# A change to a kernel

A Trainium2 kernel in raw Bass. Each change is traced through the code before it is run; then its result is given, and at the end why.

## The inputs

From the reference program:

~~~python
kernel_name = 'mk_adj_ffn_d4_adj_256_5ec9c3'
~~~

The reference program's inputs, by name, type and shape:

~~~text
x: float32 [1024, 256]
adj: int32 [1024, 1024]
L0_gnn_neigh: float32 [1024, 256]
L0_gnn_edge_emb: float32 [100000, 32]
L0_gnn_Wx1: float32 [256, 32]
L0_gnn_bx1: float32 [32]
L0_gnn_Wx2: float32 [32, 32]
L0_gnn_bx2: float32 [32]
L0_gnn_Wn1: float32 [256, 32]
L0_gnn_bn1: float32 [32]
L0_gnn_Wn2: float32 [32, 32]
L0_gnn_bn2: float32 [32]
L0_gnn_We: float32 [32, 32]
L0_gnn_be: float32 [32]
L0_gnn_Wv: float32 [256, 128]
L0_gnn_bv: float32 [128]
L0_gnn_Wfe: float32 [32, 128]
L0_gnn_bfe: float32 [128]
L0_gnn_Wfx: float32 [256, 128]
L0_gnn_bfx: float32 [128]
L0_ffn_gate_w: float32 [256, 16]
L0_ffn_gate_b: float32 [16]
L0_ffn_w1: float32 [16, 256, 512]
L0_ffn_b1: float32 [16, 512]
L0_ffn_w2: float32 [16, 512, 256]
L0_ffn_b2: float32 [16, 256]
L0_ffn_gamma: float32 [256]
L0_ffn_beta: float32 [256]
L1_gnn_W: float32 [256, 256]
L1_gnn_a_src: float32 [4, 64]
L1_gnn_a_dst: float32 [4, 64]
L1_ffn_gate_w: float32 [256, 8]
L1_ffn_gate_b: float32 [8]
L1_ffn_W1: float32 [8, 256, 512]
L1_ffn_b1: float32 [8, 512]
L1_ffn_W2: float32 [8, 512, 256]
L1_ffn_b2: float32 [8, 256]
L2_gnn_w1: float32 [256, 256]
L2_gnn_w2: float32 [256, 256]
L2_gnn_w3: float32 [256, 256]
L2_gnn_bias: float32 [256]
L2_ffn_Wr: float32 [256, 8]
L2_ffn_W1s: float32 [256, 1024]
L2_ffn_b1s: float32 [1024]
L2_ffn_W2s: float32 [1024, 256]
L2_ffn_b2s: float32 [256]
L2_ffn_W1p: float32 [8, 256, 1024]
L2_ffn_b1p: float32 [8, 1024]
L2_ffn_W2p: float32 [8, 1024, 256]
L2_ffn_b2p: float32 [8, 256]
L3_gnn_W: float32 [256, 256]
L3_gnn_a: float32 [512, 1]
L3_gnn_wtrans: float32 [512, 256]
L3_ffn_gate_w: float32 [256, 16]
L3_ffn_gate_b: float32 [16]
L3_ffn_w1: float32 [16, 256, 512]
L3_ffn_w2: float32 [16, 256, 512]
L3_ffn_w3: float32 [16, 512, 256]
~~~

## The kernel

This version passes the check below. Parts that the changes do not touch are left out, as marked.

~~~python
import concourse.bass as bass
from concourse import mybir
from contextlib import ExitStack
P = 128
N = 1024
NT = N // P
D = 256
DC = D // P
EPS = 1e-5
MASKED = -1e30
UN_NARROW, UN_WIDE = 4, 2
HEAD = 2
def build(nc, A, out):
# ... lines 14 to 25 left out
    with top:
        def keep(name, shape, dt=F32):
            return top.enter_context(nc.sbuf_tensor(name, shape, dt))
# ... lines 29 to 32 left out
        ident = keep("ident", [P, P])
# ... lines 34 to 46 left out
        more = keep("more", [1, 1], I32)
        table = keep("table", [P, 32 + UN_NARROW], U32)
        dest = keep("dest", [P, 32], U32)
        own = keep("own", [P, 32])
# ... lines 51 to 56 left out
        class Phase:
            def __init__(self, name, side="left"):
                self.name, self.side, self.ctx = name, side, ExitStack()
            def __enter__(self):
                return self
            def sb(self, name, shape, dt=F32):
                return self.ctx.enter_context(nc.sbuf_tensor(f"{self.name}_{name}", shape, dt, side=self.side))
            def ps(self, name, shape, dt=F32):
                return self.ctx.enter_context(nc.psum_tensor(f"{self.name}_{name}", shape, dt))
            def sem(self, name):
                sems.append(nc.alloc_semaphore(f"{self.name}_{name}"))
                return sems[-1]
# ... lines 69 to 116 left out
        class RowNorm:
            def __init__(self, ph, tp):
                self.tp = tp
                self.linked, self.raised = ph.sem("norm_linked"), ph.sem("norm_raised")
                self.var_ready, self.rstd_ready = ph.sem("norm_var"), ph.sem("norm_rstd")
                self.xn_ready, self.turned, self.xnT_ready = ph.sem("norm_xn"), ph.sem("norm_turned"), ph.sem("norm_xnT")
# ... lines 123 to 137 left out
            def turn(self, pe, t):
                n = len(self.tp)
                pe.wait_ge(self.xn_ready, t + 1)
                if t >= n:
                    pe.wait_ge(self.xnT_ready, t - n + 1)
                for c in range(DC):
                    ins = nc.tensor.transpose(self.tp[t % n][:, c, :], xn[:, t, c * P:(c + 1) * P], ident[:, :])
                ins.then_inc(self.turned, 1)
# ... lines 146 to 149 left out
        class Front(RowNorm):
            def __init__(self, ph, E, gw_name, gb_name, tp, psl, batches=None, raised_here=(NT - 1,)):
                super().__init__(ph, tp)
                self.raised_here, self.links = raised_here, 0
                self.batches = batches or [[t] for t in range(NT)]
                self.E, self.gw_name, self.gb_name = E, gw_name, gb_name
                self.psl = psl
                self.gw = ph.sb("front_gw", [P, DC, E])
                self.gb = ph.sb("front_gb", [P, E]) if gb_name else None
                self.loaded = ph.sem("front_loaded")
                self.summed, self.ranked, self.stored = ph.sem("front_summed"), ph.sem("front_ranked"), ph.sem("front_stored")
                self.ALL = 32 if gb_name else 16
            def load(self, sp):
                sp.dma_start(self.gw[:, :, :], A[self.gw_name].rearrange("(c p) n -> p c n", p=P)).then_inc(self.loaded, 16)
                if self.gb_name:
                    sp.dma_start(self.gb[:, :], A[self.gb_name].unsqueeze(0).to_broadcast([P, self.E]))\
                        .then_inc(self.loaded, 16)
# ... lines 167 to 202 left out
            def copy(self, dve, k):
                first, n = self.batches[k][0], len(self.batches[k])
                q = slice(first, first + n)
                dve.wait_ge(self.summed, k + 1)
                if k == 0:
                    dve.wait_ge(self.loaded, self.ALL)
# ... lines 209 to 222 left out
        class WeightedSum:
            def __init__(self, ph, room):
                K = 2
                self.K = K
                self.yg = [room[t % len(room)][:, t // len(room) * K * D:(t // len(room) + 1) * K * D]
                           .rearrange("p (k d) -> p k d", d=D) for t in range(NT)]
                self.loaded = [ph.sem(f"y_loaded{t}") for t in range(NT)]
                self.ready = ph.sem("sum_ready")
            def load(self, sp):
                y_v = y_rows[0:self.K * N, :].rearrange("(k t p) d -> p t k d", p=P, t=NT)
                for t in range(NT):
                    sp.dma_start(self.yg[t], y_v[:, t, :, :]).then_inc(self.loaded[t], 16)
            def add(self, dve, link, t, acc, base):
                dve.wait_ge(self.loaded[t], 16)
                link(nc.vector.scalar_tensor_tensor(out=acc, in0=self.yg[t][:, 0, :], scalar=wts[:, 0, t:t + 1],
                                                    in1=base, op0=ALU.mult, op1=ALU.add))
                nc.vector.scalar_tensor_tensor(out=acc, in0=self.yg[t][:, 1, :], scalar=wts[:, 1, t:t + 1],
                                               in1=acc, op0=ALU.mult, op1=ALU.add).then_inc(self.ready, 1)
        class LastLayer:
            base, arena = x, None
# ... lines 243 to 246 left out
            def sync(self, sp):
                o_v = out.rearrange("(t p) d -> p t d", p=P)
                for t in range(NT):
                    sp.wait_ge(self.sums.ready, t + 1)
# ... lines 251 to 264 left out
        class Handover:
            base, arena = x, None
# ... lines 267 to 272 left out
            def rows(self, dve, link):
                for t in range(NT + 1):
                    if t < NT:
                        self.sums.add(dve, link, t, x[:, t, :], x[:, t, :])
                        dve.wait_ge(self.sums.ready, t + 1)
# ... lines 278 to 283 left out
        def constants_gpsimd(pool, iota_i, iota_pi, made):
# ... lines 285 to 288 left out
            link(nc.gpsimd.affine_select(out=ident[:, :], in_=ident[:, :], compare_op=ALU.not_equal, fill=1.0,
                                         base=0, pattern=[[-1, P]], channel_multiplier=1))
            link(nc.gpsimd.memset(before_b[:, :], 1.0))
            link(nc.gpsimd.affine_select(out=before_b[:, :], in_=before_b[:, :], compare_op=ALU.is_gt, fill=0.0,
                                         base=0, pattern=[[1, P]], channel_multiplier=-1))
# ... lines 294 to 315 left out
        def attention(block, ph, heads, slope, lowest, rows, rest, values, width, finish,
# ... lines 317 to 321 left out
            pT = [ph.sb(f"pT{n}", [P, NT, P]) for n in range(2)]
            small = ph.sb("small", [P, 4, units])
            gm, bent, b1, b2 = (small[:, n, :] for n in range(4))
# ... lines 325 to 328 left out
            sloped, shifted, turned = ph.sem("sloped"), ph.sem("shifted"), ph.sem("turned")
# ... lines 330 to 335 left out
            def _(dve):
# ... lines 337 to 346 left out
                def shift(u):
                    dve.wait_ge(sloped, u + 1)
                    if u >= 2:
                        dve.wait_ge(turned, 2 * (u - 1))
# ... lines 351 to 371 left out
            def _(pool):
                link = linker(pool, pool_done)
                for u in range(units):
# ... lines 375 to 379 left out
                    nc.gpsimd.tensor_tensor(b2[:, c], b1[:, c], rest[:, c], ALU.subtract).then_inc(biased, 1)
# ... lines 381 to 385 left out
            def _(act):
# ... lines 387 to 392 left out
                def exp_of(u):
                    for hf in range(2):
                        act.wait_ge(turned, 2 * u + hf + 1)
# ... lines 396 to 416 left out
            def _(pe):
                if "tensor" in extra:
                    extra["tensor"](pe)
                def turn(u):
                    pe.wait_ge(shifted, u + 1)
                    for hf in range(2):
                        if u >= deep:
                            pe.wait_ge(exped, 2 * (u - deep) + hf + 1)
                        for c in range(hf * NT // 2, (hf + 1) * NT // 2):
                            ins = nc.tensor.transpose(tp[u % deep][:, c, :], lm[u % 2][:, c * P:(c + 1) * P],
                                                      ident[:, :])
                        ins.then_inc(turned, 1)
                def weigh(u):
                    k, part = divmod(u, group)
# ... lines 431 to 453 left out
        def attend(block, ph, front, heads, slope, lowest, rows, rest, values, width, finish, scores, done, free=0,
                   settle=None, more=(), group=1, behind=4):
# ... lines 456 to 553 left out
        def graph0(gate_of):
            HID, OUT, ED = 32, 128, 32
            with Phase("g0") as ph:
# ... lines 557 to 562 left out
                with Phase("p0") as pp:
# ... lines 564 to 610 left out
                    def _(sp):
                        sp.dma_start(x[:, :, :], A["x"].rearrange("(t p) d -> p t d", p=P)).then_inc(x_loaded, 16)
# ... lines 613 to 617 left out
                        for t in range(NT):
                            sp.dma_start(adj[:, t, :], A["adj"][t * P:(t + 1) * P, :]).then_inc(adj_loaded[t], 16)
# ... lines 620 to 771 left out
        class BeforeGraph1(Handover):
            H, DH, SLOPE = 4, 64, 0.2
            base = xn
            def __init__(self, ph):
                H, DH = self.H, self.DH
                self.rest = ph.sb("rest", [P, NT, H])
                self.dst = ph.sb("dst", [P, H, N])
                self.V = ph.sb("V", [P, NT, H, DH + 1])
                self.w = ph.sb("w", [P, DC, D])
                self.wr = ph.sb("wr", [P, DC, D])
                self.a = ph.sb("a", [P, DC, 2])
                self.a_parted, self.parted = ph.sb("a_parted", [P, DC, 2, 2]), ph.sem("parted")
                self.wa = ph.sb("wa", [P, DC, H])
                self.wab = ph.sb("wab", [P, DC, H, P])
                self.weights_loaded, self.post_loaded = ph.sem("weights_loaded"), ph.sem("post_loaded")
                self.shifted = ph.sem("shifted")
                self.folded, self.spread = ph.sem("folded"), ph.sem("spread")
                self.columns, self.valued = ph.sem("columns"), ph.sem("valued")
                self.columns_kept, self.values_kept = ph.sem("columns_kept"), ph.sem("values_kept")
# ... lines 791 to 801 left out
            def prefetch(self, sp):
                sp.dma_start(self.w[:, :, :], A["L1_gnn_WT"].rearrange("(c p) n -> p c n", p=P)).then_inc(self.weights_loaded, 16)
                sp.dma_start(self.wr[:, :, :], A["L1_gnn_W"].rearrange("(c p) n -> p c n", p=P)).then_inc(self.weights_loaded, 16)
                sp.dma_start(self.a[:, :, :].rearrange("p c k -> p (c k)"), A["L1_gnn_aT"]).then_inc(self.weights_loaded, 16)
                for dst, name in ((self.gamma, "L0_ffn_gamma"), (self.beta, "L0_ffn_beta")):
                    sp.dma_start(dst[:, :], A[name].unsqueeze(0).to_broadcast([P, D])).then_inc(self.post_loaded, 16)
# ... lines 808 to 822 left out
            def tensor(self, pe):
# ... lines 824 to 832 left out
                pe.wait_ge(self.sums.ready, 1)
# ... lines 834 to 841 left out
            def project(self, pe, t):
                H = self.H
# ... lines 844 to 851 left out
                ins.then_inc(self.columns, 1)
# ... lines 853 to 860 left out
            def scalar(self, act):
                H, DH, SLOPE = self.H, self.DH, self.SLOPE
                nc.scalar.activation(spent[:, :], power[:, 0, :], ACT.Exp)
                def keep(t):
                    act.wait_ge(self.columns, t + 1)
                    nc.scalar.activation(self.dst[:, :, t * P:(t + 1) * P], self.pd[t % 2][:, :, :], ACT.Copy)\
                        .then_inc(self.columns_kept, 1)
                    act.wait_ge(self.valued, t + 1)
                    nc.scalar.activation(self.rest[:, t, :], self.pv[t % 2][:, D:D + H], ACT.Copy, scale=1.0 - SLOPE)
                    nc.scalar.activation(self.V[:, t, :, 0:DH], self.pv[t % 2][:, 0:D].rearrange("p (h d) -> p h d", h=H),
                                         ACT.Copy).then_inc(self.values_kept, 1)
# ... lines 872 to 876 left out
            def vector_idle(self, dve):
                H, DH = self.H, self.DH
# ... lines 879 to 881 left out
                for k in range(2):
                    part = slice(k * DH, (k + 1) * DH)
# ... lines 884 to 886 left out
            def vector(self, dve):
# ... lines 888 to 892 left out
                def summed(t):
                    z = self.z[:, t, :]
                    self.sums.add(dve, link, t, z, xn[:, t, 0:D])
                    dve.wait_ge(self.sums.ready, t + 1)
# ... lines 897 to 921 left out
        def graph1(before, gate_of):
            H, DH, SLOPE = before.H, before.DH, before.SLOPE
            rest, dst, V = before.rest, before.dst, before.V
            with Phase("g1") as ph:
                r, part = ph.sb("r", [P, NT, H, 1]), [ph.sb(f"part{n}", [P, H, DH]) for n in range(2)]
# ... lines 927 to 938 left out
        class BeforeGraph2(Handover):
            KINDS, AHEAD = 3, 1
            def __init__(self, ph):
                KINDS, size = self.KINDS, NT * self.KINDS * D
                self.arena = ph.sb("arena", [P, size], F32R)[:, :]
                self.high = ph.sb("high", [P, NT, KINDS, D], F32R)
                self.low = self.arena.rearrange("p (t v d) -> p t v d", t=NT, v=KINDS)
                self.w, self.bias = ph.sb("w", [P, DC, KINDS, D]), ph.sb("bias", [P, D])
                self.adjT = [ph.sb(f"adjT{n}", [P, NT, P], I32) for n in range(2)]
                self.mask = [ph.sb(f"mask{n}", [P, KINDS, NT, P], F32R) for n in range(2)]
                self.pso = [ph.ps(f"pso{n}", [P, D]) for n in range(2)]
                self.loaded, self.masked = ph.sem("loaded"), ph.sem("masked")
                self.adjT_loaded = [ph.sem(f"adjT_loaded{n}") for n in range(2)]
                self.multiplied, self.rounded, self.split = ph.sem("multiplied"), ph.sem("rounded"), ph.sem("split")
# ... lines 953 to 956 left out
            def prefetch(self, sp):
                for v in range(self.KINDS):
                    sp.dma_start(self.w[:, :, v, :], A[f"L2_gnn_w{v + 1}"].rearrange("(c p) n -> p c n", p=P))\
                        .then_inc(self.loaded, 16)
                sp.dma_start(self.bias[:, :], A["L2_gnn_bias"].unsqueeze(0).to_broadcast([P, D])).then_inc(self.loaded, 16)
# ... lines 962 to 980 left out
            def tensor(self, pe):
                pe.wait_ge(self.loaded, 16 * (self.KINDS + 1))
# ... lines 983 to 1004 left out
            def scalar(self, act):
                for t in range(NT + 1):
                    if t < NT:
                        self.norm.place(act, t)
                    if t >= 1:
                        act.wait_ge(self.multiplied, t)
                        pair, last = self.psh[(t - 1) % 2]
                        nc.scalar.activation(self.high[:, t - 1, 0:2, :], pair, ACT.Copy)
                        nc.scalar.activation(self.high[:, t - 1, 2:3, :], last, ACT.Copy).then_inc(self.rounded, 1)
# ... lines 1014 to 1017 left out
            def vector(self, dve):
                link = linker(dve, self.linked)
                def lower(t):
                    dve.wait_ge(self.rounded, t + 1)
                    pair, last = self.psh[t % 2]
# ... lines 1023 to 1025 left out
                for t in range(NT + 3):
                    if 1 <= t <= NT:
                        self.norm.norm(dve, t - 1)
                    if t < NT:
                        self.sums.add(dve, link, t, x[:, t, :], x[:, t, :])
                        dve.wait_ge(self.sums.ready, t + 1)
# ... lines 1032 to 1034 left out
        def graph2(before, gate_of, own_weights):
            first = before.AHEAD
            with Phase("g2") as ph:
# ... lines 1038 to 1040 left out
                masked, summed, added, biased = ph.sem("masked"), ph.sem("summed"), ph.sem("added"), ph.sem("biased")
                vd, own_loaded = ph.sem("vd"), ph.sem("own_loaded")
# ... lines 1043 to 1045 left out
                def _(sp):
                    for t in range(2, NT):
# ... lines 1048 to 1050 left out
                        if t == 3:
                            front.load(sp)
                            for buf, src in own_weights:
                                sp.dma_start(buf, src).then_inc(own_loaded, 16)
                    front.store(sp)
                @block.tensor
                def _(pe):
                    for t in range(NT):
                        if t >= 2:
                            pe.wait_ge(masked, t - 1)
                            pe.wait_ge(added, t - 1)
                        if t >= first:
                            for c in range(NT):
                                ins = before.product(t, c)
                            ins.then_inc(summed, 1)
# ... lines 1066 to 1081 left out
                def _(dve):
# ... lines 1083 to 1086 left out
                    for t in range(NT):
                        if t >= 1 and t + 1 < NT:
                            dve.wait_ge(adjT_loaded[(t + 1) % 2], 16 * ((t + 1) // 2))
                            if t > first:
                                dve.wait_ge(summed, t - first)
# ... lines 1092 to 1096 left out
                        if t >= first:
                            dve.wait_ge(summed, t + 1 - first)
                        nc.vector.tensor_tensor(x[:, t, :], x[:, t, :], before.pso[t % 2][:, :], ALU.add).then_inc(added, 1)
                        dve.wait_ge(added, t + 1)
# ... lines 1101 to 1106 left out
        class BeforeGraph3(Handover):
            EARLY = NT // 2
            def __init__(self, ph, room):
                self.V = room
                self.projected, self.placed = ph.sem("projected"), ph.sem("placed")
                self.rest = ph.sb("rest", [P, NT, 2])
                self.dst = ph.sb("dst", [P, 2, N])
                self.wt = ph.sb("wt", [P, DC, 2, D])
                self.wT = ph.sb("wT", [P, DC, D])
                self.a = ph.sb("a", [P, 2, DC])
                self.wa = ph.sb("wa", [P, DC, 2])
                self.wab = ph.sb("wab", [P, DC, P])
                self.weights_loaded, self.wt_loaded = ph.sem("weights_loaded"), ph.sem("wt_loaded")
                self.folded, self.spread = ph.sem("folded"), ph.sem("spread")
                self.columns, self.owns, self.kept = ph.sem("columns"), ph.sem("owns"), ph.sem("dst_kept")
# ... lines 1122 to 1127 left out
            def prefetch(self, sp):
                sp.dma_start(self.wT[:, :, :], A["L3_gnn_WT"].rearrange("(f p) d -> p f d", p=P)).then_inc(self.weights_loaded, 16)
                sp.dma_start(self.a[:, :, :].rearrange("p k f -> p (k f)"), A["L3_gnn_aT"]).then_inc(self.weights_loaded, 16)
# ... lines 1131 to 1135 left out
            def tensor(self, pe):
# ... lines 1137 to 1145 left out
                for t in range(NT + 1):
                    if t < NT:
                        self.norm.turn(pe, t)
                    if t >= 1:
# ... lines 1150 to 1154 left out
                        if t % (NT // 2) == 0:
                            ins.then_inc(self.columns, 1)
# ... lines 1157 to 1189 left out
            def keep(self, act, hf):
                act.wait_ge(self.columns, hf + 1)
                ps, q = self.half(hf)
                nc.scalar.activation(self.dst[:, 0, q], ps, ACT.Copy).then_inc(self.kept, 1)
            def vector(self, dve):
# ... lines 1195 to 1204 left out
                for hf in range(2):
                    dve.wait_ge(self.kept, hf + 1)
# ... lines 1207 to 1212 left out
        def graph3(before, gate_of):
            SLOPE = 0.2
            rest, dst, V = before.rest, before.dst, before.V
            with Phase("g3") as ph:
# ... lines 1217 to 1261 left out
                attend(block, ph, front, 2, SLOPE, lambda u: u % 2 == 1, lambda u: dst[:, u % 2, :],
# ... lines 1263 to 1265 left out
                       more={"tensor": project, "scalar_early": place, "scalar_step": scalar_step,
                             "scalar_end": lambda act: exp_step(NT - 1, act), "vector_step": vector_step,
                             "vector_end": lambda dve, link: elu(NT - 1, dve, link)})
        def gate(ph, L, E, all_probs, un, function, spare, room, dense):
# ... lines 1270 to 1274 left out
            both = ph.sb("both", [P, NT + 1, E], BF16)
            filled, tiles = ph.sb("filled", [P, E], U32), ph.sb("tiles", [P, E], U32)
            base = ph.sb("base", [P, E])
# ... lines 1278 to 1305 left out
            tiles_known, rows_known, turns_known = ph.sem("tiles_known"), ph.sem("rows_known"), ph.sem("turns_known")
# ... lines 1307 to 1335 left out
            def scalar_column(act):
                act.wait_ge(on_tiles, 1)
                nc.scalar.activation(token[:, :, 1, :], on_tile[:, :, :], ACT.Copy, scale=iota_p[:, :]).then_inc(weighted, 1)
                nc.scalar.activation(spent[:, :], power[:, 0, :], function)
            links = []
            def vector_onehots(dve):
# ... lines 1342 to 1351 left out
            def vector_slots(dve):
# ... lines 1353 to 1362 left out
                nc.vector.tensor_scalar(more[:, :], turns[0:1, :], float(-HEAD), None, ALU.add).then_inc(turns_known, 1)
# ... lines 1364 to 1374 left out
            def vector_tiles(dve):
# ... lines 1376 to 1381 left out
            def vector_columns(dve):
                link = links[0]
# ... lines 1384 to 1394 left out
            def vector_rows(dve):
                link = links[0]
# ... lines 1397 to 1400 left out
                nc.vector.tensor_scalar(table[:, 0:R], row[:, :], N - 1, None, ALU.bitwise_and).then_inc(rows_known, 1)
            def vector_experts(dve):
                link = links[0]
                link(nc.vector.tensor_reduce(et[:, :], past[:, :, :], AX.X, ALU.add))
                nc.vector.tensor_scalar(etab[0:1, 0:R], et[:, :], float(E - 1), None, ALU.min).then_inc(tiles_known, 1)
            def vector_dest(dve):
                link = linker(dve, ph.sem("dest_linked"))
                link(nc.vector.scalar_tensor_tensor(out=none[:, :], in0=row[:, :], scalar=0.0, in1=own[:, 0:R],
# ... lines 1409 to 1414 stand in the diff
                else:
                    link(nc.vector.tensor_scalar(den[:, 1, :], den[:, 0, :], 1.0, None, ALU.add))
                link(nc.vector.reciprocal(wts[:, 0, :], den[:, 1, :]))
                link(nc.vector.tensor_tensor(wts[:, 1, :], den[:, 0, :], wts[:, 0, :], ALU.mult))
                if dense:
                    for k in range(2):
                        ins = nc.vector.tensor_tensor(nth[:, k, :, :], oh[:, k, :, :], bc(wts[:, k, :].unsqueeze(2), [P, NT, E]),
                                                      ALU.mult)
                    link(ins)
# ... lines 1424 to 1430 stand in the diff
                self.E, self.name, self.pT = E, name, pT
                self.rows, self.turned_rows = ph.sb("dense", [P, NT, E]), ph.sb("denseT", [E, N])
                self.b2 = ph.sb("b2", [E, D])
                self.ready, self.turned, self.kept = ph.sem("dense_ready"), ph.sem("dense_turned"), ph.sem("dense_kept")
                self.loaded, self.summed, self.added = ph.sem("b2_loaded"), ph.sem("bias_summed"), ph.sem("bias_added")
            def load(self, sp):
                sp.dma_start(self.b2[:, :], A[self.name][0:self.E, :]).then_inc(self.loaded, 16)
            def turn(self, pe, n):
                if n >= 2:
                    pe.wait_ge(self.kept, n - 1)
                for part in range(DC):
                    ins = nc.tensor.transpose(self.pT[n % 2][0:self.E, part, :], self.rows[:, n * DC + part, :], ident[:, :])
                ins.then_inc(self.turned, 1)
            def keep(self, act):
                for n in range(NT // DC):
                    act.wait_ge(self.turned, n + 1)
                    nc.scalar.activation(self.turned_rows[:, n * DC * P:(n + 1) * DC * P].rearrange("e (c q) -> e c q", c=DC),
                                         self.pT[n % 2][0:self.E, :, :], ACT.Copy).then_inc(self.kept, 1)
            def sum(self, pe):
                pe.wait_ge(self.loaded, 16)
                pe.wait_ge(self.kept, NT // DC)
                for t in range(NT):
                    if t >= 2:
                        pe.wait_ge(self.added, t - 1)
                    nc.tensor.matmul(self.pT[t % 2][:, :, :].rearrange("p c q -> p (c q)"), self.turned_rows[:, t * P:(t + 1) * P],
                                     self.b2[:, :], start=True, stop=True).then_inc(self.summed, 1)
                pe.wait_ge(self.added, NT)
            def add(self, dve, target):
                for t in range(NT):
# ... lines 1460 to 1465 stand in the diff
                self.h_hi, self.h_lo, self.w2_hi, self.w2_lo, self.ys = h_hi, h_lo, w2_hi, w2_lo, ys
                self.loaded = loaded
                self.risen, self.ready, self.rounded = ph.sem("own_risen"), ph.sem("own_ready"), ph.sem("own_rounded")
                self.split, self.fallen, self.kept = ph.sem("own_split"), ph.sem("own_fallen"), ph.sem("own_kept")
                self.w_rounded, self.w_split = ph.sem("own_w_rounded"), ph.sem("own_w_split")
            def rise(self, pe, k):
                F = self.FC * P
                if k == 0:
                    pe.wait_ge(self.loaded, 48)
                if k >= 2:
                    pe.wait_ge(self.ready, k - 1)
                for f in range(self.FC):
                    for c in range(DC):
                        ins = nc.tensor.matmul(self.pH[k % 2][:, f, :], w1_own[:, c * F + f * P:c * F + (f + 1) * P],
                                               xnT[:, c, k * P:(k + 1) * P], start=(c == 0), stop=(c == DC - 1))
                ins.then_inc(self.risen, 1)
            def fall(self, pe, k):
                pe.wait_ge(self.w_split, 1)
                pe.wait_ge(self.split, k + 1)
                if k >= 2:
                    pe.wait_ge(self.kept, k - 1)
                m = k % 2
                for f in range(self.FC):
                    for n, (h, w) in enumerate(((self.h_hi, self.w2_hi), (self.h_hi, self.w2_lo), (self.h_lo, self.w2_hi))):
                        ins = nc.tensor.matmul(self.pY[m][:, :], h[m][:, f, :], w[:, f * D:(f + 1) * D],
                                               start=(f == 0 and n == 0), stop=(f == self.FC - 1 and n == 2))
                ins.then_inc(self.fallen, 1)
            def clear(self, pe, b):
                if b == 1:
                    pe.wait_ge(self.ready, NT)
            def round_weights(self, act):
                act.wait_ge(self.loaded, 48)
                nc.scalar.activation(self.w2_hi[:, :], w2_own[:, :], ACT.Copy).then_inc(self.w_rounded, 1)
            def activate(self, act, k):
# ... lines 1500 to 1507 left out
                ins.then_inc(self.ready, 1)
                act.wait_ge(self.ready, k + 1)
                nc.scalar.activation(self.h_hi[m][:, :, :], self.hT[m], ACT.Copy).then_inc(self.rounded, 1)
# ... lines 1511 to 1519 left out
            def end(self, dve, k):
                m = k % 2
                dve.wait_ge(self.fallen, k + 1)
                nc.vector.tensor_tensor(self.ys[m][:, :], self.pY[m][:, :], b2_own[:, :], ALU.add).then_inc(self.kept, 1)
                dve.wait_ge(self.kept, k + 1)
                nc.vector.tensor_tensor(x[:, k, :], x[:, k, :], self.ys[m][:, :], ALU.add)
        def experts(L, E, F, kind, all_probs, own_loaded, w1_name, w2_name, b2_name, after):
            UN = un = UN_WIDE if own_loaded else UN_NARROW
            T = loop_tiles(E, UN)
            FC = F // P
            up = 2 if kind == "silu" else 1
            function = {"relu": ACT.Relu, "gelu": ACT.Gelu, "silu": ACT.Silu}[kind]
            W1C = up * DC * F + (0 if kind == "silu" else FC)
            LEAST = 2 * N // P // UN
            LAG = UN + (2 if own_loaded else 1)
            with Phase(f"r{L}") as pr, Phase(f"e{L}") as ph:
                pT = [pr.ps(f"pT{n}", [P, DC, P]) for n in range(2)]
# ... lines 1537 to 1545 stand in the diff
                ys = [ph.sb(f"ys{n}", [P, D]) for n in range(UN)]
                idx = [ph.sb(f"idx{n}", [P, 1], U32) for n in range(UN)]
                if after.arena is None:
                    h_hi, h_lo = ([ph.sb(f"{k}{n}", [P, FC, P], F32R) for n in range(2)] for k in ("h_hi", "h_lo"))
                    w2_hi, w2_lo = ([ph.sb(f"{k}{n}", [P, FC * D], F32R) for n in range(2)] for k in ("w2_hi", "w2_lo"))
                else:
                    W2C, HC = FC * D, FC * P
                    w2_hi, w2_lo = ([after.arena[:, n * W2C:(n + 1) * W2C] for n in (2 * k, 2 * k + 1)] for k in range(2))
                    h_hi, h_lo = ([after.arena[:, 4 * W2C + n * HC:4 * W2C + (n + 1) * HC].rearrange("p (f q) -> p f q", q=P)
# ... lines 1555 to 1557 left out
                if own_loaded:
# ... lines 1559 to 1569 left out
                turned, xsT_ready = ph.sem("turned"), ph.sem("xsT_ready")
# ... lines 1571 to 1573 left out
                after.attach(ph, sums, pT, pY, pH)
                block = ph.block()
                w1_v, w2_v = A[w1_name], A[w2_name]
                def loop(eng, step):
                    eng.wait_ge(turns_known, 1)
                    further = eng.value_load(more[0:1, 0:1], min_val=LEAST - HEAD, max_val=T // UN - HEAD)
# ... lines 1580 to 1587 left out
                own = OwnTiles(ph, FC, function, pH, pY, hT, h_hi, h_lo, w2_hi[1], w2_lo[1], ys, own_loaded) if own_loaded else None
                def before(i, b, by):
                    return i + (b - by) // UN, (b - by) % UN
                def early(i, b, n):
                    return isinstance(i, int) and UN * i + b < n
                @block.sync
# ... lines 1594 to 1605 stand in the diff
                    def step(i, b):
                        t = UN * i + b
                        e = sp.value_load(etab[0:1, bass.ds(t, 1)], min_val=0, max_val=E - 1)
                        if early(i, b, UN):
                            sp.wait_ge(w1_loaded[b], 16)
# ... lines 1611 to 1626 left out
                    sums.load(sp)
                    after.sync(sp)
                @block.gpsimd
                def _(pool):
# ... lines 1631 to 1637 left out
                    def load(i, b):
                        t = UN * i + b
                        if not early(i, b, UN):
                            pool.wait_ge(turned, t - UN + 1)
                        pool.wait_ge(idx_ready, t + 1)
                        pool.nop(nofuse=True)
                        pool.indirect_dma_start(out=xs[b][:, :], out_offset=None, in_=xn_rows[:, :],
                                                in_offset=bass.IndirectOffsetOnAxis(ap=idx[b][:, :], axis=0))\
                            .then_inc(xs_loaded[b], 16)
                    def step(i, b):
                        load(i, b)
# ... lines 1649 to 1655 left out
                    after.gpsimd(pool)
                @block.tensor
                def _(pe):
                    def turn(i, b):
                        t = UN * i + b
                        pe.wait_ge(xs_loaded[b], 16 * (i + 1))
                        if not early(i, b, 2):
                            pe.wait_ge(xsT_ready, t - 1)
                        for c in range(DC):
                            ins = nc.tensor.transpose(pT[b % 2][:, c, :], xs[b][:, c * P:(c + 1) * P], ident[:, :])
                        ins.then_inc(turned, 1)
                    def rise(i, b):
                        t = UN * i + b
                        pe.wait_ge(w1_loaded[b], 16 * (i + 2))
# ... lines 1670 to 1675 stand in the diff
                                ins = nc.tensor.matmul(pH[b % 2][:, f, :], w1[b][:, at:at + P], xsT[b % 2][:, c, :],
                                                       start=(c == 0), stop=(c == DC - 1))
                        ins.then_inc(h_summed, 1)
                    def fall(i, b):
                        t = UN * i + b
                        pe.wait_ge(w2_split, t + 1)
                        pe.wait_ge(h_split, t + 1)
                        if own and early(i, b, UN):
                            pe.wait_ge(own.kept, NT - 1 + b)
# ... lines 1685 to 1687 left out
                        for f in range(FC):
                            for n, (h, w) in enumerate(((h_hi, w2_hi), (h_hi, w2_lo), (h_lo, w2_hi))):
                                ins = nc.tensor.matmul(pY[m][:, :], h[m][:, f, :], w[m][:, f * D:(f + 1) * D],
                                                       start=(f == 0 and n == 0), stop=(f == FC - 1 and n == 2))
                        ins.then_inc(y_summed, 1)
                    def step(i, b):
                        second = early(i, b, 2) and not early(i, b, 1) and not own
                        if second:
                            rise(*before(i, b, 1))
                        turn(i, b)
                        if own and early(i, b, UN):
                            own.clear(pe, b)
                        if not early(i, b, 1) and not second:
                            rise(*before(i, b, 1))
                        if own and early(i, b, 2) and b == 1:
                            own.fall(pe, NT - 1)
# ... lines 1704 to 1706 left out
                    if own:
                        for k in range(NT):
                            own.rise(pe, k)
                            if k == 0:
                                ranks(pe)
                            if k > 0:
                                own.fall(pe, k - 1)
                            if k == 4:
                                table_of_pairs(pe)
# ... lines 1716 to 1735 stand in the diff
                    def step(i, b):
                        t = UN * i + b
                        act.wait_ge(w2_loaded[b], 16 * (i + 2))
                        if own and early(i, b, UN):
                            act.wait_ge(own.fallen, NT - 1 + b)
                            act.wait_ge(own.split, NT - 1 + b)
                        if not early(i, b, 2):
                            act.wait_ge(y_summed, t - 1)
                        nc.scalar.activation(w2_hi[b % 2][:, :], w2[b][:, :], ACT.Copy).then_inc(w2_rounded, 1)
                        act.wait_ge(h_summed, t + 1)
                        if kind == "silu":
                            if not early(i, b, 2):
                                act.wait_ge(h_ready, t - 1)
                            nc.scalar.activation(sg[b % 2][:, :, :], pH[b % 2][:, 0:FC, :], function)\
                                .then_inc(h_gated, 1)
                        else:
                            if not early(i, b, 2):
                                act.wait_ge(h_split, t - 1)
                            for f in range(FC):
                                b1 = w1[b][:, DC * F + f:DC * F + f + 1]
                                ins = nc.scalar.activation(hT[b % 2][:, f, :], pH[b % 2][:, f, :],
                                                           function, bias=b1)
                            ins.then_inc(h_ready, 1)
                        act.wait_ge(h_ready, t + 1)
                        nc.scalar.activation(h_hi[b % 2][:, :, :], hT[b % 2], ACT.Copy).then_inc(h_rounded, 1)
                    exps, slots, column = gate_scalar
                    exps(act)
                    if own:
                        own.round_weights(act)
                        for k in range(NT):
                            own.activate(act, k)
                            if k == 1:
                                slots(act)
                            if k == 2:
                                column(act)
# ... lines 1771 to 1778 stand in the diff
                def _(dve):
                    def copy(i, b):
                        t = UN * i + b
                        dve.wait_ge(turned, t + 1)
                        if not early(i, b, 2):
                            dve.wait_ge(h_summed, t - 1)
                        nc.vector.tensor_copy(xsT[b % 2][:, :, :], pT[b % 2][:, :, :]).then_inc(xsT_ready, 1)
# ... lines 1786 to 1788 left out
                    def product(i, b):
# ... lines 1790 to 1793 left out
                        nc.vector.tensor_tensor(hT[b % 2], sg[b % 2][:, :, :], pH[b % 2][:, FC:2 * FC, :],
# ... lines 1795 to 1803 left out
                    def end(i, b):
# ... lines 1805 to 1809 left out
                        nc.vector.tensor_copy(ys[b][:, :], pY[b % 2][:, :]).then_inc(y_ready, 1)
                    def step(i, b):
# ... lines 1812 to 1817 left out
                        if own and early(i, b, 2) and b == 1:
                            own.end(dve, NT - 1)
                        if not early(i, b, 2):
                            end(*before(i, b, 2))
                    def first_rows(dve):
# ... lines 1823 to 1841 stand in the diff
                        product(last, UN - 1)
# ... lines 1843 to 1850 stand in the diff
            experts(L, E, F, kind, all_probs, own_loaded, f"w1_{L}", f"w2_{L}", f"b2_{L}" if b2 else None, after)
        def layer_end():
            nc.clear_and_free_semaphores(sems)
            sems.clear()
            nc.all_engine_barrier()
# ... lines 1856 to 1863 left out
        ffn(1, 8, 512, "gelu", before2, all_probs=True)
        layer_end()
        with Phase("own") as po:
# ... lines 1867 to 1869 left out
            own_weights = [(w1_own[:, :], A["w1_2"][8, :, :]), (w2_own[:, :], A["w2_2"][8, :, :]),
                           (b2_own[:, :], A["b2_2"][8, :].unsqueeze(0).to_broadcast([P, D]))]
            own_loaded = graph2(before2, (8, "L2_ffn_Wr", None), own_weights)
# ... lines 1873 to 1880 left out
def _arrays(inputs):
# ... lines 1882 to 1884 left out
    def rows(w):
# ... lines 1886 to 1911 left out
def kernel(**inputs):
# ... lines 1913 to 1917 left out
    A = {n: nc.dram_tensor(n + "_in", v.shape, mybir.dt.from_np(v.dtype), kind="ExternalInput").ap()
# ... lines 1919 to 1923 left out
~~~

## The check

Each version is built for the chip and then run in the instruction-level simulator with its race detector on. The run must end, and the outputs must be finite and agree with the reference within bounds. A version can fail by a data race, a semaphore race, a deadlock, NaN or inf, wrong values, a read of memory that it has not written, or a refusal by the build. The simulator fills memory that was never written with NaN and refuses most reads of bytes that still belong to an earlier tile. The race detector takes semaphore waits and drains, with what follows from them, as order. Queue order serves between TensorE's matmuls and transposes, except in the row-tile case below; on another engine it does not order a compute instruction's write after an earlier compute instruction's read, whatever the distance. It also counts as data races, when nothing orders them, two engines on one PSUM bank and 32-partition quadrant, reads included; two matmuls from different row tiles of one tiling mode into one bank and quadrant; and two Pool instructions in which different Q7 cores both read or both write the same 16 partitions, the cores being counted from each operand's start partition. A wait on an engine's compute instruction covers its earlier compute instructions. Most reads of SBUF or PSUM bytes last written under another tensor's name are refused, padding included.

## Change 1, to the kernel above

~~~diff
--- before.py
+++ after.py
@@ -1409,6 +1409,8 @@
                                                     op0=ALU.is_equal, op1=ALU.mult))
                 nc.vector.scalar_tensor_tensor(out=dest[:, 0:R], in0=row[:, :], scalar=-float(CODE * P), in1=none[:, :],
                                                op0=ALU.add, op1=ALU.add)
+            def vector_weights(dve):
+                link = links[0]
                 dve.wait_ge(exped, 1)
                 if all_probs:
                     link(nc.vector.tensor_reduce(den[:, 1, :], ez[:, :, :], AX.X, ALU.add))
@@ -1424,7 +1426,8 @@
                     nc.vector.tensor_tensor(dense.rows[:, :, :], nth[:, 0, :, :], nth[:, 1, :, :], ALU.add)\
                         .then_inc(dense.ready, 1)
             return ((tensor_ranks, tensor_table), (scalar_exps, scalar_slots, scalar_column),
-                    (vector_onehots, vector_slots, vector_tiles, vector_columns, vector_rows, vector_experts, vector_dest),
+                    (vector_onehots, vector_slots, vector_tiles, vector_columns, vector_weights, vector_rows, vector_experts,
+                     vector_dest),
                     tiles_known, rows_known, turns_known)
         class SecondBiases:
             def __init__(self, ph, E, name, pT):
@@ -1460,6 +1463,50 @@
                     dve.wait_ge(self.summed, t + 1)
                     nc.vector.tensor_tensor(target[:, t, 0:D], target[:, t, 0:D],
                                             self.pT[t % 2][:, :, :].rearrange("p c q -> p (c q)"), ALU.add).then_inc(self.added, 1)
+        class GapBiases:
+            def __init__(self, ph, E, name, pT, pY, pH):
+                self.E, self.name = E, name
+                self.pT = [t[:, :, :].rearrange("p c q -> p (c q)") for t in pT] + [t[:, :] for t in pY]
+                self.pS = [h[:, :, :].rearrange("p f q -> p (f q)").rearrange("p (t d) -> p t d", d=D) for h in pH]
+                self.rows, self.turned_rows = ph.sb("dense", [P, NT, E]), ph.sb("denseT", [E, N])
+                self.b2 = ph.sb("b2", [E, D])
+                self.ready, self.turned, self.kept = ph.sem("dense_ready"), ph.sem("dense_turned"), ph.sem("dense_kept")
+                self.loaded, self.summed, self.added = ph.sem("b2_loaded"), ph.sem("bias_summed"), ph.sem("bias_added")
+                self.tiles_over = ph.sem("tiles_over")
+            def load(self, sp):
+                sp.dma_start(self.b2[:, :], A[self.name][0:self.E, :]).then_inc(self.loaded, 16)
+            def turn(self, pe):
+                pe.wait_ge(self.ready, 1)
+                for n in range(NT // DC):
+                    for part in range(DC):
+                        ins = nc.tensor.transpose(self.pT[n][0:self.E, part * P:(part + 1) * P], self.rows[:, n * DC + part, :],
+                                                  ident[:, :])
+                    ins.then_inc(self.turned, 1)
+            def keep(self, act):
+                for n in range(NT // DC):
+                    act.wait_ge(self.turned, n + 1)
+                    nc.scalar.activation(self.turned_rows[:, n * DC * P:(n + 1) * DC * P], self.pT[n][0:self.E, :], ACT.Copy)\
+                        .then_inc(self.kept, 1)
+            def sum(self, pe, rows_known):
+                pe.wait_ge(self.loaded, 16)
+                for pair in range(NT // 2):
+                    pe.wait_ge(self.kept, pair + 1 if pair < NT // 2 - 1 else NT // DC)
+                    if pair == 1:
+                        pe.wait_ge(rows_known, 1)
+                    if pair >= 2:
+                        pe.wait_ge(self.added, pair - 1)
+                    for t in (2 * pair, 2 * pair + 1):
+                        ins = nc.tensor.matmul(self.pS[pair % 2][:, t % 2, :], self.turned_rows[:, t * P:(t + 1) * P],
+                                               self.b2[:, :], start=True, stop=True)
+                    ins.then_inc(self.summed, 1)
+            def clear(self, pe, b):
+                pe.wait_ge(self.added, NT // 2 - 1 + b)
+            def add(self, dve, target):
+                for pair in range(NT // 2):
+                    dve.wait_ge(self.summed, pair + 1)
+                    two = slice(2 * pair, 2 * pair + 2)
+                    nc.vector.tensor_tensor(target[:, two, 0:D], target[:, two, 0:D], self.pS[pair % 2][:, :, :], ALU.add)\
+                        .then_inc(self.added, 1)
         class OwnTiles:
             def __init__(self, ph, FC, function, pH, pY, hT, h_hi, h_lo, w2_hi, w2_lo, ys, loaded):
                 self.FC, self.function, self.pH, self.pY, self.hT = FC, function, pH, pY, hT
@@ -1537,9 +1584,10 @@
                 pY = [pr.ps(f"pY{n}", [P, D]) for n in range(2)]
                 pH = [pr.ps(f"pH{n}", [P, up * FC, P]) for n in range(2)]
                 room = [h[:, :, :].rearrange("p f q -> p (f q)") for h in (pT if own_loaded else pH)]
-                biases = SecondBiases(pr, E, b2_name, pT) if b2_name else None
+                gap = b2_name and not own_loaded
+                biases = GapBiases(pr, E, b2_name, pT, pY, pH) if gap else SecondBiases(pr, E, b2_name, pT) if b2_name else None
                 gate_tensor, gate_scalar, gate_vector, tiles_known, rows_known, turns_known = \
-                    gate(pr, L, E, all_probs, un, function, None if own_loaded else pY[1][:, 0:P], room, biases)
+                    gate(pr, L, E, all_probs, un, function, None if own_loaded or gap else pY[1][:, 0:P], room, biases)
                 w1 = [ph.sb(f"w1{n}", [P, W1C]) for n in range(UN)]
                 w2 = [ph.sb(f"w2{n}", [P, FC * D]) for n in range(UN)]
                 xs = [ph.sb(f"xs{n}", [P, D]) for n in range(UN)]
@@ -1594,12 +1642,14 @@
                 def _(sp):
                     def guess(b):
                         return b * E // UN
+                    if gap:
+                        biases.load(sp)
                     for b in range(UN):
                         if kind == "silu" and b == UN - 1:
                             sp.wait_ge(xs_loaded[0], 16)
                         sp.dma_start(w1[b][:, :], w1_v[guess(b), :, :]).then_inc(w1_loaded[b], 16)
                         sp.dma_start(w2[b][:, :], w2_v[guess(b), :, :]).then_inc(w2_loaded[b], 16)
-                    if biases:
+                    if biases and not gap:
                         biases.load(sp)
                     after.prefetch(sp)
                     sp.wait_ge(tiles_known, 1)
@@ -1670,6 +1720,8 @@
                         pe.wait_ge(xsT_ready, t + 1)
                         if not early(i, b, 2):
                             pe.wait_ge(h_ready, t - 1)
+                        elif gap:
+                            biases.clear(pe, b)
                         for f in range(up * FC):
                             for c in range(DC):
                                 at = (f // FC * DC + c) * F + f % FC * P
@@ -1716,20 +1768,25 @@
                     else:
                         ranks(pe)
                         table_of_pairs(pe)
+                        if gap:
+                            biases.turn(pe)
+                            biases.sum(pe, rows_known)
                     last = loop(pe, step)
-                    if biases:
+                    if own:
                         pe.wait_ge(biases.ready, 1)
                         biases.turn(pe, 0)
                     rise(last, UN - 1)
-                    if biases:
+                    if own:
                         biases.turn(pe, 1)
                     fall(last, UN - 2)
-                    if biases:
+                    if own:
                         biases.turn(pe, 2)
                     fall(last, UN - 1)
-                    if biases:
+                    if own:
                         biases.turn(pe, 3)
                         biases.sum(pe)
+                    if gap:
+                        pe.wait_ge(biases.tiles_over, 1)
                     after.tensor(pe)
                 @block.scalar
                 def _(act):
@@ -1771,8 +1828,10 @@
                     else:
                         slots(act)
                         column(act)
+                        if gap:
+                            biases.keep(act)
                     loop(act, step)
-                    if biases:
+                    if own:
                         biases.keep(act)
                     after.scalar(act)
                 @block.vector
@@ -1823,19 +1882,21 @@
                         dve.wait_ge(rows_known, 1)
                         for b in range(UN):
                             next_rows(b, b)
-                    onehots, slots, tiles, columns, rows, experts_known, destinations = gate_vector
+                    onehots, slots, tiles, columns, weights, rows, experts_known, destinations = gate_vector
                     onehots(dve)
                     if own:
                         for k in range(NT):
                             for part in {0: [slots, own.split_weights], 1: [tiles], 2: [columns, experts_known],
-                                         5: [rows, first_rows, destinations]}.get(k, []):
+                                         5: [rows, first_rows, destinations, weights]}.get(k, []):
                                 part(dve)
                             own.split_hidden(dve, k)
                             if k > 0:
                                 own.end(dve, k - 1)
                     else:
-                        for part in (slots, tiles, columns, rows, first_rows, experts_known, destinations):
+                        for part in (slots, tiles, columns, weights, rows, first_rows, experts_known, destinations):
                             part(dve)
+                        if biases:
+                            biases.add(dve, after.base)
                     last = loop(dve, step)
                     split_w2(last, UN - 1)
                     if kind == "silu":
@@ -1843,8 +1904,10 @@
                     split_h(last, UN - 1)
                     end(last, UN - 2)
                     end(last, UN - 1)
+                    if gap:
+                        nc.vector.memset(more[:, :], 0).then_inc(biases.tiles_over, 1)
                     after.vector_idle(dve)
-                    if biases:
+                    if own:
                         biases.add(dve, after.base)
                     after.vector(dve)
         def ffn(L, E, F, kind, after, b2=True, all_probs=False, own_loaded=None):
~~~

### Trace

1. The diff, hunk by hunk.
 - `vector_dest` is cut after `dest`. The remainder becomes `vector_weights`, using `links[0]` (`den`, `wts`, `nth`, `dense.rows`).
 - The gate's vector tuple gains a member.
 - New `GapBiases`: views of pT/pY/pH, tiles `dense`, `denseT`, `b2`, six old-style semaphores and `tiles_over`.
 - `gap` selects it; the gate's `spare` becomes None under gap.
 - SP loads `b2` first.
 - `rise` gains `clear` on early trips.
 - PE runs `turn` and `sum` before the loop, and waits `tiles_over` after it. The old interleaved turns stay for `own` only.
 - ACT runs `keep` before the loop.
 - DVE runs weights between columns and rows, `add` before the loop, and a memset of `more` after `end`.

2. Weights moved. Does anything lack order? The section starts with `dve.wait_ge(exped, 1)`, then a linked write of `den[:, 1, :]`. That link waits on a DVE instruction and covers all earlier DVE reads, so rewriting `nth` later is ordered after DVE readers in slots, tiles and columns. `reciprocal` and both `wts` writes are linked, `link(ins)` covers both `nth` products, and `dense.rows` follows with `.then_inc(dense.ready, 1)`. Whether another engine still reads `nth` at this point lies in omitted gate lines. `links[0]` is one linker used in DVE order. In the `own` list weights come after destinations, as the code ran before.

3. `dest` loses the links that followed it. Does a reader get it early? In gap order destinations is the last gate part. The y result is copied in `end`, after `y_summed`, which needs `h_split` from DVE instructions issued after `dest`; a wait on those covers `dest`. A use by a later `y_ready` is covered likewise.

4. PE `turn`, with NT = 8 and DC = 2: n = 0..3 write pT0, pT1, pY0, pY1, rows 0:E, two 128-column halves each, after `ready` ≥ 1. Each has its own tensor, so no reuse wait is needed among them. An earlier PSUM user of pY1 was `spare`, now None; the gate's `room` for non-own layers is pH. A transpose of `[P, E]` gives `[E, P]`, legal. ACT `keep` n waits `turned` ≥ n+1 and reads `pT[n][0:E, :]` into `denseT` columns 256n..256n+255.

5. `sum`: pair 0 waits `kept` ≥ 1 and reads `denseT` tiles 0 and 1, exactly what keep 0 wrote. Pair 1 waits 2, pair 2 waits 3, pair 3 waits `NT // DC` = 4. Each pair writes both halves of pH[pair % 2]: for F = 512, [P, 4, 128] is 512 fp32, one bank, viewed as t = 2, d = 256. Both matmuls have start=True; by the Trainium skill's PSUM page a first matmul clears bits, not data, and neither half accumulates further, so the first half survives. The width of layer 0 is on omitted lines; layer 1 is 512.

6. Is pH free when pair 0 overwrites gate data? `ready` comes after slots, tiles and columns on DVE, and `kept` ≥ 1 covers ACT's slots and column, which precede `keep`. Only vector_rows comes later on DVE; pair 1 waits `rows_known`. This is sound if the table sits in `room[1]`, which fits the None spare with two rooms; the gate lines that choose it are omitted. A None spare that opened a new PSUM tensor instead would be tight: pT, pY, pH and `pso` are already eight tensors in layer 1. The own layer also passes None, and the wait on `rows_known` at pair 1 points to a room being reused.

7. pH reuse by pairs 2 and 3: `added` ≥ 1 and ≥ 2, so adds 0 and 1 have finished reading pH0 and pH1. In the loop, `rise` for b = 0 waits `added` ≥ 3 (pairs 0 and 2 read pH0), and b = 1 waits 4 (pairs 1 and 3 read pH1). From the third tile on, `h_ready` t-1 rules. The loop's first `turn` overwrites pT0 with no wait, yet PE has already passed `kept` ≥ 4, so ACT is done with pT and pY.

8. Can the new chain lock? PE: ranks, table, `ready`. DVE: columns, weights (needs only ACT exps), then rows (needs PE's table, issued before `turn`). ACT: exps, slots, column, keep. PE sum pair 1 needs `rows_known`, which needs the table only; pair 2 needs add 0, after first_rows, experts and destinations, none of which shows a wait on PE's loop. `b2` is SP's first DMA. No cycle appears.

9. `add` before the loop changes x, or xn for layer 0's successor. Is xn still being read? The gather reads `xn_rows` in DRAM, filled by `front.store` in the graph's block. `front` is local to the graph and `experts` receives no handle on it, so a wait on `stored` belongs in the omitted store lines. In the printed lines `xnT` is read by `OwnTiles` only, which gap excludes. Each add has one PSUM input and distinct x tiles. `sums.add` reads the base only after y rows reload, a chain that passes later DVE increments, so the read-after-write is ordered.

10. The memset of `more`: all engines read it by `value_load` at the start of `loop`. Is the write ordered after those? PE and ACT reads precede `h_summed` and `h_rounded`, which DVE waits on. SP's read precedes loop weight DMAs that ACT waits on before `w2_rounded`. Pool's precedes gathers that lead through `turned`. DVE's own read is covered through `h_split` and then `y_summed` before `end`. All close. int32 0 into SBUF is legal.

11. Removed blocks. The old `sum` held PE until `added` ≥ NT, thus until DVE had left pY and pH. `tiles_over` now comes after `end(last, UN - 1)`, so `after.tensor` finds both banks read out, and ACT's pH reads precede `h_ready`. ACT no longer waits in `keep` after the loop: `after.scalar` in BeforeGraph1 first writes `spent`, ACT's own scratch, then waits norm and `columns`; BeforeGraph2 waits norm and `multiplied`. For the silu layer `gap` is falsy and `own` None, so nothing bias-related runs; for `own`, every bias call remains.

12. Forecast. No printed line leaves a race, cycle or wrong count. The riskiest new access is PE's bias sum into pH while the gate's table is still there, closed by `pe.wait_ge(rows_known, 1)` for pair 1 and by `ready` with `kept` for pair 0. What remains open is in omitted gate lines. A pass is the likeliest result, with a PSUM race as the main alternative.

Verdict before the run: it passes the check (chance of passing: 74 in 100).

### Result

The version passed the check. It also gave the right result on a Trainium2 chip.

## Why change 1 passed

A near version failed with a data race:

~~~text
PsumBankConflict: PSUM bank conflict (core 0): PE WRITE(r1_pY0) and the earlier DVE READ(r1_pY0) both use PSUM bank 4, partitions 0-31, and nothing orders them: the earlier instruction is DVE instruction #805 and engine PE is only synchronized with DVE instructions through #803.
Prior Instruction I-7172 : DVE TensorCopy out=[dt.float32@e1_ys2_set:[[256, 128], [1, 256]]] in=[dt.float32@r1_pY0_set:[[256, 128], [1, 256]]]  update:S[e1_y_ready]++1
[cut]
~~~

From that version to this one:

~~~diff
--- before.py
+++ after.py
@@ -1473,4 +1473,5 @@
                 self.ready, self.turned, self.kept = ph.sem("dense_ready"), ph.sem("dense_turned"), ph.sem("dense_kept")
                 self.loaded, self.summed, self.added = ph.sem("b2_loaded"), ph.sem("bias_summed"), ph.sem("bias_added")
+                self.tiles_over = ph.sem("tiles_over")
             def load(self, sp):
                 sp.dma_start(self.b2[:, :], A[self.name][0:self.E, :]).then_inc(self.loaded, 16)
@@ -1785,4 +1786,6 @@
                         biases.turn(pe, 3)
                         biases.sum(pe)
+                    if gap:
+                        pe.wait_ge(biases.tiles_over, 1)
                     after.tensor(pe)
                 @block.scalar
@@ -1902,4 +1905,6 @@
                     end(last, UN - 2)
                     end(last, UN - 1)
+                    if gap:
+                        nc.vector.memset(more[:, :], 0).then_inc(biases.tiles_over, 1)
                     after.vector_idle(dve)
                     if own:
~~~

The easiest place to break was the end of the expert loop. Before the change, the final `biases.sum(pe)` ended in `pe.wait_ge(self.added, NT)`, and those `added` increments come from DVE after `end(last, UN - 2)` and `end(last, UN - 1)`. PE therefore could not reach `after.tensor(pe)` until DVE had read both `pY` banks. Moving the bias sum in front of the loop removes that wait for the gap layers.

The near version had no replacement. Its message shows DVE #805 copying `r1_pY0` into `e1_ys2`, which is `end(last, UN - 2)` with `UN_NARROW` = 4, while PE was ordered with DVE only through #803. The PE write is likely in `after.tensor`; the message does not name its instruction.

Here the `memset` of `more`, issued after both copies, increments `tiles_over`, and PE waits for it. The check's rule decides: a wait on an engine's compute instruction covers its earlier compute instructions, and two engines on one bank and quadrant need an order. The Trainium skill's PSUM page says that two engines on one bank and quadrant at the same time raise a hardware error, which an unordered pair allows. This version also gave the right result on the chip; no chip run of the near version is given.

The trace in hindsight. Step 11 decided it: it names the lost `added` ≥ NT wait and finds `tiles_over` after the last `end`. Step 12 ranks the early pH sum as the riskiest access, while the near run shows the loop's end to be the place that broke. Recounted: pairs 2 and 3 wait `added` ≥ 1 and 2, and `clear` waits 3 and 4.

Steps 2, 5, 6 and 9 rest on left-out lines: `nth` readers, layer 0's width, the use of `room` and `spare`, `xnT` "read by `OwnTiles` only". So does step 11 for the silu layer's `gap`. The pass settles these doubts for the simulator: no conflict, refusal or wrong value came of them.

To carry over. When a block with a final wait is moved ahead of a loop, list which PSUM reads by another engine that wait also ordered, and check that something still orders the next PE write to the banks after them, such as a wait on an increment of those reads or of a later compute instruction of that engine.
